# A change to a kernel

A Trainium2 kernel in Tile for eight cores. Each change is traced through the code before it is run; then its result is given, and at the end why.

## The reference

~~~python
import numpy as np
import jax
import jax.numpy as jnp
def _softmax(x, axis=-1):
    return jax.nn.softmax(x, axis=axis)
def _gelu(x):
    return jax.nn.gelu(x, approximate=True)
def _silu(x):
    return jax.nn.silu(x)
def _sigmoid(x):
    return jax.nn.sigmoid(x)
def _layernorm(x, axis=-1, eps=1e-05):
    m = jnp.mean(x, axis=axis, keepdims=True)
    v = jnp.var(x, axis=axis, keepdims=True)
    return (x - m) / jnp.sqrt(v + eps)
def _scatter_add(tgt, idx, src, axis=0):
    return tgt.at[idx].add(src)
def _segment_sum(src, seg, n):
    return jax.ops.segment_sum(src, seg, n)
kernel_name = 'mk_sandwich_d1_jaxref_r8_87afa9'
def setup_float32(seed: int=0):
    np.random.seed(seed)
    _w = jnp.asarray
    def _L0_attn_setup():
        import jax, jax.numpy as jnp
        import numpy as np
        from jax import lax
        D_MODEL = 128
        N_HEADS = 8
        D_HEAD = 64
        D_INNER = N_HEADS * D_HEAD
        B, T = (4, 512)
        LN_EPS = 1e-05
        NORM_EPS = 1e-12
        key = jax.random.key(0)
        ks = jax.random.split(key, 6)
        s_proj = (2.0 / (D_MODEL + D_INNER)) ** 0.5
        x = jax.random.normal(ks[0], (B, T, D_MODEL), jnp.float32)
        Wq = jax.random.normal(ks[1], (D_MODEL, D_INNER), jnp.float32) * s_proj
        Wk = jax.random.normal(ks[2], (D_MODEL, D_INNER), jnp.float32) * s_proj
        Wv = jax.random.normal(ks[3], (D_MODEL, D_INNER), jnp.float32) * s_proj
        Wa = jax.random.normal(ks[4], (D_MODEL, D_INNER), jnp.float32) * s_proj
        ba = jnp.full((D_INNER,), 3.0, jnp.float32)
        Wo = jax.random.normal(ks[5], (D_INNER, D_MODEL), jnp.float32) * s_proj
        gamma = jnp.ones((D_MODEL,), jnp.float32)
        beta = jnp.zeros((D_MODEL,), jnp.float32)
        return {'x': x, 'Wq': Wq, 'Wk': Wk, 'Wv': Wv, 'Wa': Wa, 'ba': ba, 'Wo': Wo, 'gamma': gamma, 'beta': beta}
    _L0_attn_in = _L0_attn_setup()
    def _L0_ffn_setup():
        import jax, jax.numpy as jnp
        import numpy as np
        B, S, D = (1, 256, 128)
        E, K, F = (8, 2, 176)
        NS = 2
        SCALE = 2.5
        def _swiglu_mlp(x, wg, wu, wd):
            return jax.nn.silu(x @ wg) * (x @ wu) @ wd
        key = jax.random.key(0)
        ks = jax.random.split(key, 8)
        s = 0.02
        return {'hidden_states': jax.random.normal(ks[0], (B, S, D), jnp.float32), 'gate_w': jax.random.normal(ks[1], (E, D), jnp.float32) * s, 'w_gate': jax.random.normal(ks[2], (E, D, F), jnp.float32) * s, 'w_up': jax.random.normal(ks[3], (E, D, F), jnp.float32) * s, 'w_down': jax.random.normal(ks[4], (E, F, D), jnp.float32) * s, 'sw_gate': jax.random.normal(ks[5], (D, F * NS), jnp.float32) * s, 'sw_up': jax.random.normal(ks[6], (D, F * NS), jnp.float32) * s, 'sw_down': jax.random.normal(ks[7], (F * NS, D), jnp.float32) * s}
    _L0_ffn_in = _L0_ffn_setup()
    _d = {'L0_attn_x': _L0_attn_in['x'], 'L0_attn_Wq': _L0_attn_in['Wq'], 'L0_attn_Wk': _L0_attn_in['Wk'], 'L0_attn_Wv': _L0_attn_in['Wv'], 'L0_attn_Wa': _L0_attn_in['Wa'], 'L0_attn_ba': _L0_attn_in['ba'], 'L0_attn_Wo': _L0_attn_in['Wo'], 'L0_attn_gamma': _L0_attn_in['gamma'], 'L0_attn_beta': _L0_attn_in['beta'], 'L0_ffn_gate_w': _L0_ffn_in['gate_w'], 'L0_ffn_w_gate': _L0_ffn_in['w_gate'], 'L0_ffn_w_up': _L0_ffn_in['w_up'], 'L0_ffn_w_down': _L0_ffn_in['w_down'], 'L0_ffn_sw_gate': _L0_ffn_in['sw_gate'], 'L0_ffn_sw_up': _L0_ffn_in['sw_up'], 'L0_ffn_sw_down': _L0_ffn_in['sw_down']}
    _x0 = _d['L0_attn_x']
    _d['L0_attn_x'] = jax.random.normal(jax.random.fold_in(jax.random.key(0), 1), (8, 1024, 128), dtype=_x0.dtype)
    del _x0
    return _d
def reference_float32(L0_attn_x, L0_attn_Wq, L0_attn_Wk, L0_attn_Wv, L0_attn_Wa, L0_attn_ba, L0_attn_Wo, L0_attn_gamma, L0_attn_beta, L0_ffn_gate_w, L0_ffn_w_gate, L0_ffn_w_up, L0_ffn_w_down, L0_ffn_sw_gate, L0_ffn_sw_up, L0_ffn_sw_down):
    def _L0_attn_ref(x, Wq, Wk, Wv, Wa, ba, Wo, gamma, beta):
        import jax, jax.numpy as jnp
        import numpy as np
        from jax import lax
        D_MODEL = 128
        N_HEADS = 8
        D_HEAD = 64
        D_INNER = N_HEADS * D_HEAD
        B, T = (4, 512)
        LN_EPS = 1e-05
        NORM_EPS = 1e-12
        Bx, Tx, _ = x.shape
        residual = x
        mu = jnp.mean(x, axis=-1, keepdims=True)
        var = jnp.var(x, axis=-1, keepdims=True)
        xn = (x - mu) / jnp.sqrt(var + LN_EPS) * gamma + beta
        def heads(y):
            return jnp.moveaxis(y.reshape(Bx, Tx, N_HEADS, D_HEAD), 1, 0)
        q = heads(xn @ Wq)
        k = heads(xn @ Wk)
        v = heads(xn @ Wv)
        alpha = jax.nn.sigmoid(heads(xn @ Wa + ba))
        knorm = jnp.linalg.norm(k, axis=-1, keepdims=True)
        k = k / jnp.maximum(knorm, NORM_EPS)
        def step(S, inp):
            q_t, k_t, v_t, a_t = inp
            S = a_t[..., None] * S + k_t[..., None] * v_t[..., None, :]
            o_t = jnp.einsum('bhji,bhj->bhi', S, q_t)
            return (S, o_t)
        S0 = jnp.zeros((Bx, N_HEADS, D_HEAD, D_HEAD), x.dtype)
        _, outs = lax.scan(step, S0, (q, k, v, alpha))
        out = jnp.moveaxis(outs, 0, 1).reshape(Bx, Tx, D_INNER) @ Wo
        return out + residual
    def _L0_ffn_ref(hidden_states, gate_w, w_gate, w_up, w_down, sw_gate, sw_up, sw_down):
        import jax, jax.numpy as jnp
        import numpy as np
        B, S, D = (1, 256, 128)
        E, K, F = (8, 2, 176)
        NS = 2
        SCALE = 2.5
        def _swiglu_mlp(x, wg, wu, wd):
            return jax.nn.silu(x @ wg) * (x @ wu) @ wd
        identity = hidden_states
        x = hidden_states.reshape(-1, hidden_states.shape[-1])
        T = x.shape[0]
        logits = x.astype(jnp.float32) @ gate_w.astype(jnp.float32).T
        scores = jax.nn.softmax(logits, axis=-1)
        topk_w, topk_i = jax.lax.top_k(scores, K)
        topk_w = topk_w / (topk_w.sum(-1, keepdims=True) + 1e-20) * SCALE
        combine = jnp.zeros((T, E), jnp.float32).at[jnp.arange(T)[:, None], topk_i].set(topk_w)
        g = jax.nn.silu(jnp.einsum('td,edf->etf', x, w_gate)) * jnp.einsum('td,edf->etf', x, w_up)
        expert_out = jnp.einsum('etf,efd->etd', g, w_down)
        y = jnp.einsum('te,etd->td', combine, expert_out).astype(x.dtype)
        y = y.reshape(identity.shape)
        return y + _swiglu_mlp(identity, sw_gate, sw_up, sw_down)
    x = L0_attn_x
    x = x + _layernorm(_L0_attn_ref(_layernorm(x, axis=-1), L0_attn_Wq, L0_attn_Wk, L0_attn_Wv, L0_attn_Wa, L0_attn_ba, L0_attn_Wo, L0_attn_gamma, L0_attn_beta), axis=-1)
    x = x + _layernorm(_L0_ffn_ref(_layernorm(x, axis=-1), L0_ffn_gate_w, L0_ffn_w_gate, L0_ffn_w_up, L0_ffn_w_down, L0_ffn_sw_gate, L0_ffn_sw_up, L0_ffn_sw_down), axis=-1)
    return x
_drawn_inputs = setup_float32
def setup_float32(seed=0):
    import zlib
    import numpy as np
    out = dict(_drawn_inputs(seed))
    spreads = {'L0_attn_ba': (3.0, 0.2), 'L0_attn_gamma': (1.0, 0.2), 'L0_attn_beta': (0.0, 0.1)}
    factors = {}
    for name, (base, spread) in spreads.items():
        noise = np.random.default_rng([zlib.crc32(name.encode()), seed]).standard_normal(out[name].shape)
        drawn = base * np.exp(spread * noise) if base else spread * noise
        out[name] = jnp.asarray(drawn.astype(out[name].dtype))
    for name, factor in factors.items():
        out[name] = (out[name] * factor).astype(out[name].dtype)
    return out
def setup_inputs():
    return {k: jnp.asarray(v).astype(jnp.bfloat16) for k, v in setup_float32(0).items()}
def reference(**inputs):
    out = reference_float32(**{k: v.astype(jnp.float32) for k, v in inputs.items()})
    return jax.tree.map(lambda v: v.astype(jnp.bfloat16), out)
~~~

## The kernel

This version passes the check below.

~~~python
from contextlib import ExitStack
import concourse.bass as bass
import concourse.tile as tile
from concourse import mybir
BF = mybir.dt.bfloat16
F32 = mybir.dt.float32
FH = mybir.dt.float16
ALU = mybir.AluOpType
ACT = mybir.ActivationFunctionType
AX = mybir.AxisListType
PE = mybir.EngineType.PE
T = 1024
D = 128
DH = 64
NC = 8
E = 8
LN_EPS = 1e-5
GROUP = [list(range(8))]
ROWS = [128, 128, 96] + [128] * 11
def input_shard_spec():
    return {"L0_attn_x": (("core_a", "core_b", "hbm"), None, None)}
def kernel(tc, ins, outs):
    nc = tc.nc
    out = outs[0]
    V, S, G, P = nc.vector, nc.scalar, nc.gpsimd, nc.tensor
    def bc(ap, shape):
        return ap.broadcast_to(shape)
    with (
        tc.sbuf_pool(name="const", bufs=1) as cst,
        tc.sbuf_pool(name="work", bufs=1) as wk,
        tc.psum_pool(name="ps", bufs=1) as ps,
        ExitStack() as stack,
    ):
        wide = [stack.enter_context(tc.psum_pool(name="wide", bufs=1))]
        def big(name, dtype=F32, shape=None):
            return wide[0].tile(shape or [128, 1024], dtype, name=name, tag="big", bufs=3)
        def single(name, tag, dtype=F32, shape=None):
            return wide[0].tile(shape or [128, 512], dtype, name=name, tag=tag, bufs=3 if tag == "g" else 2)
        def small(name, dtype=F32, shape=None):
            return ps.tile(shape or [128, 512], dtype, name=name, tag="small", bufs=2)
        x = cst.tile([128, NC, D], BF, name="x")
        gam = cst.tile([128, 1], BF, name="gam")
        bet = cst.tile([128, 1], BF, name="bet")
        wz = cst.tile([128, 512], BF, name="wz")
        bap = cst.tile([128, 512], BF, name="bap")
        ws = {n: cst.tile([128, 512], BF, name=n) for n in ("Wa", "Wk", "Wq", "Wv")}
        wo = cst.tile([128, 4, 128], BF, name="wo")
        gw = cst.tile([E, D], BF, name="gw")
        wg = cst.tile([128, 14, 128], BF, name="wg")
        wu = cst.tile([128, 14, 128], BF, name="wu")
        wd = cst.tile([128, 14, 128], BF, name="wd")
        def load_inputs():
            V.memset(wz[:], 0.0)
            V.memset(bap[:], 0.0)
            xsrc = ins["L0_attn_x"][0, :, :].rearrange("(h p c) d -> p h c d", h=2, p=128)
            nc.sync.dma_start(out=x[:, 0:4, :], in_=xsrc[:, 0, :, :])
            nc.scalar.dma_start(out=x[:, 4:8, :], in_=xsrc[:, 1, :, :])
            nc.sync.dma_start(out=gam[:], in_=ins["L0_attn_gamma"][:].unsqueeze(1))
            nc.sync.dma_start(out=bet[:], in_=ins["L0_attn_beta"][:].unsqueeze(1))
            nc.sync.dma_start(out=ws["Wa"][:], in_=ins["L0_attn_Wa"][:, :])
            nc.sync.dma_start(out=bap[0:1, :], in_=ins["L0_attn_ba"][:].unsqueeze(0))
            for n in ("Wk", "Wq", "Wv"):
                nc.sync.dma_start(out=ws[n][:], in_=ins["L0_attn_" + n][:, :])
            nc.sync.dma_start(out=wo[:], in_=ins["L0_attn_Wo"][:, :].rearrange("(h p) d -> p h d", p=128))
            nc.sync.dma_start(out=gw[:], in_=ins["L0_ffn_gate_w"][:, :])
        def load_ffn():
            sd = ins["L0_ffn_sw_down"]
            ed = ins["L0_ffn_w_down"].rearrange("e f d -> f e d")
            nc.sync.dma_start(out=wd[:, 0:2, :], in_=sd[0:256, :].rearrange("(a f) d -> f a d", a=2))
            nc.sync.dma_start(out=wd[0:96, 2, :], in_=sd[256:352, :])
            nc.sync.dma_start(out=wd[:, 3:11, :], in_=ed[0:128, :, :])
            for t in range(3):
                nc.sync.dma_start(out=wd[:, 11 + t, :], in_=ins["L0_ffn_w_down"][:, 128 + 16 * t:144 + 16 * t, :])
            for w, sn, en in ((wg, "sw_gate", "w_gate"), (wu, "sw_up", "w_up")):
                s_ = ins["L0_ffn_" + sn]
                e_ = ins["L0_ffn_" + en].rearrange("e d f -> d e f")
                nc.sync.dma_start(out=w[:, 0:2, :], in_=s_[:, 0:256].rearrange("d (a f) -> d a f", a=2))
                nc.sync.dma_start(out=w[:, 2, 0:96], in_=s_[:, 256:352])
                nc.sync.dma_start(out=w[:, 3:11, :], in_=e_[:, :, 0:128])
                for t in range(3):
                    nc.sync.dma_start(out=w[:, 11 + t, :].rearrange("d (e j) -> d e j", e=E), in_=e_[:, :, 128 + 16 * t:144 + 16 * t])
        ident = cst.tile([128, 128], BF, name="ident")
        idh = cst.tile([128, 128], FH, name="idh")
        nidh = cst.tile([128, 128], FH, name="nidh")
        tri = cst.tile([128, 128], BF, name="tri")
        trc = cst.tile([128, 128], BF, name="trc")
        row0 = cst.tile([128, 128], BF, name="row0")
        ones2 = cst.tile([128, 2], BF, name="ones2")
        mhalf = cst.tile([128, 8], F32, name="mhalf")
        epsc = cst.tile([128, 1], F32, name="epsc")
        gamf = cst.tile([128, 1], F32, name="gamf")
        betf = cst.tile([128, 1], F32, name="betf")
        def constants():
            G.memset(ident[:], 0.0)
            G.affine_select(out=ident[:], in_=ident[:], compare_op=ALU.not_equal, fill=1.0, base=0,
                            pattern=[[-1, 128]], channel_multiplier=1)
            G.memset(tri[:], 1.0)
            G.affine_select(out=tri[:], in_=tri[:], compare_op=ALU.is_ge, fill=0.0, base=0,
                            pattern=[[1, 128]], channel_multiplier=-1)
            V.memset(mhalf[:], -0.5)
            V.memset(ones2[:], 0.0)
            V.memset(ones2[0:64, 0:1], 1.0)
            V.memset(ones2[64:128, 1:2], 1.0)
            V.memset(row0[:], 0.0)
            V.memset(row0[0:1, :], 1.0)
            V.memset(epsc[:], LN_EPS)
            V.tensor_copy(idh[:], ident[:])
            V.tensor_scalar(out=nidh[:], in0=ident[:], scalar1=-0.5, scalar2=None, op0=ALU.mult)
        def late_constants():
            V.tensor_scalar(out=trc[:], in0=tri[:], scalar1=-0.5, scalar2=None, op0=ALU.add)
            for hp in range(4):
                V.memset(Dg[hp][:, 0:1], 0.0)
            G.memset(wd[96:128, 2, :], 0.0)
        st = wk.tile([128, NC, 6], F32, name="st")
        mv = wk.tile([128, NC, 2], F32, name="mv")
        ve = wk.tile([128, 2, NC], F32, name="ve")
        rs = wk.tile([128, 2, NC], F32, name="rs")
        xc = wk.tile([128, NC, D], F32, name="xc")
        z = wk.tile([128, NC, D], FH, name="z")
        xa = wk.tile([128, NC, D], FH, name="xa")
        xnT = wk.tile([128, T], FH, name="xnT")
        sp = wk.tile([128, NC, 512], BF, name="sp")
        Sl = [wk.tile([128, DH, 3], FH, name=f"Sl{hp}") for hp in range(4)]
        Su = [wk.tile([128, DH, 4], FH, name=f"Su{hp}") for hp in range(4)]
        oT = wk.tile([128, 4, T], FH, name="oT")
        ss = wk.tile([128, 3, NC], F32, name="ss")
        rr = wk.tile([128, 3, NC], F32, name="rr")
        x1c = wk.tile([128, NC, D], F32, name="x1c")
        x1 = wk.tile([128, NC, D], F32, name="x1")
        hb = wk.tile([128, NC, D], FH, name="hb")
        hT = wk.tile([128, T], FH, name="hT")
        junk = wk.tile([128, 128], F32, name="junk")
        cw = wk.tile([128, NC, E], BF, name="cw")
        cT = wk.tile([E, T], BF, name="cT")
        cd = nc.dram_tensor("cdram", [E, T], BF)
        cb = wk.tile([128, E, T], BF, name="cb")
        woc = cst.tile([128, 4, 128], FH, name="woc")
        wdc = cst.tile([128, 14, 128], BF, name="wdc")
        gwT = cst.tile([128, E], BF, name="gwT")
        PIECES = [(0, 0, 4), (1, 0, 2), (1, 2, 2)]
        res = [wk.tile([128, n, D], BF, name=f"res{k}") for k, (_, _, n) in enumerate(PIECES)]
        allr = [wk.tile([128, 8, n, D], BF, name=f"allr{k}") for k, (_, _, n) in enumerate(PIECES)]
        def ln_stats(c):
            V.bn_stats(out=st[:, c, :], in_=x[:, c, :])
        def ln_rs(a, n, on_act):
            sl = slice(a, a + n)
            for c in range(a, a + n):
                V.bn_aggr(out=mv[:, c, :], in_=st[:, c, :])
            V.tensor_scalar(out=ve[:, 0, sl], in0=mv[:, sl, 1], scalar1=1.0 + LN_EPS, scalar2=LN_EPS * LN_EPS,
                            op0=ALU.mult, op1=ALU.add)
            if on_act:
                S.activation(out=ve[:, 0, sl], in_=ve[:, 0, sl], func=ACT.Ln)
                S.activation(out=rs[:, 0, sl], in_=ve[:, 0, sl], func=ACT.Exp, scale=-0.5)
            else:
                G.tensor_tensor(out=rs[:, 0, sl], in0=ve[:, 0, sl], in1=mhalf[:, 0:n], op=ALU.pow)
        def ln_z(c, eng):
            eng.tensor_scalar(out=z[:, c, :], in0=x[:, c, :], scalar1=mv[:, c, 0:1], scalar2=rs[:, 0, c:c + 1],
                              op0=ALU.subtract, op1=ALU.mult)
        zp = {}
        def ln_t(c):
            if c % 2 == 0:
                zp[c // 2] = small("zp", FH, [128, 256])
            P.transpose(zp[c // 2][:, (c % 2) * 128:(c % 2 + 1) * 128], z[:, c, :], idh[:])
        def ln_evac(h, j, on_act):
            o = xnT[:, h * 512:(h + 1) * 512].rearrange("d (p c) -> d c p", c=4)[:, 2 * j:2 * j + 2, :]
            i = zp[2 * h + j][:].rearrange("d (c p) -> d c p", c=2)
            if on_act:
                S.activation(out=o, in_=i, func=ACT.Identity, scale=gamf[:], bias=betf[:])
            else:
                V.tensor_scalar(out=o, in0=i, scalar1=gamf[:], scalar2=betf[:], op0=ALU.mult, op1=ALU.add)
        def gates(c):
            ap_ = big("aps", shape=[128, 2, 512])
            for i in range(2):
                P.matmul(ap_[:, i, :], xnT[:, (c + i) * 128:(c + i + 1) * 128], ws["Wa"][:], start=True, stop=False)
                P.matmul(ap_[:, i, :], row0[:], bap[:], start=False, stop=True)
            S.activation(out=sp[:, c:c + 2, :], in_=ap_[:], func=ACT.Softplus, scale=-1.0)
        def proj_half(t, w, hp, i):
            P.matmul(t[:, i * 512:(i + 1) * 512], ws[w][:, hp * 128:(hp + 1) * 128], xnT[:, i * 512:(i + 1) * 512],
                     start=True, stop=True)
        def proj(w, hp, name):
            t = big(name)
            for i in range(2):
                proj_half(t, w, hp, i)
            return t
        sq01 = [wk.tile([128, T], BF, name=f"sq{hp}", tag="sq", bufs=4) for hp in range(2)]
        sq23 = wk.tile([128, 2, T], BF, name="sq23", tag="ek", bufs=2)
        sq = [sq01[0][:], sq01[1][:], sq23[:, 0, :], sq23[:, 1, :]]
        def ksquare(hp, kp, eng):
            kc = wk.tile([128, T], BF, name="kc", tag="ktT", bufs=2)
            V.tensor_copy(kc[:], kp[:])
            eng.tensor_tensor(out=sq[hp], in0=kc[:], in1=kc[:], op=ALU.mult)
        kc0 = wk.tile([128, T], BF, name="kc", tag="ktT", bufs=2)
        def ksquare_half(i):
            t, c = small("knh"), slice(i * 512, (i + 1) * 512)
            P.matmul(t[:], ws["Wk"][:, 0:128], xnT[:, c], start=True, stop=True)
            V.tensor_copy(kc0[:, c], t[:])
            V.tensor_tensor(out=sq01[0][:, c], in0=kc0[:, c], in1=kc0[:, c], op=ALU.mult)
        def ksquare23_mm(i):
            t = big("kn", shape=[128, 2, 512])
            for j in range(2):
                P.matmul(t[:, j, :], ws["Wk"][:, (2 + j) * 128:(3 + j) * 128], xnT[:, i * 512:(i + 1) * 512], start=True, stop=True)
            return t
        def ksquare23(i, t, on_act):
            if on_act:
                S.activation(out=sq23[:, :, i * 512:(i + 1) * 512], in_=t[:], func=ACT.Square)
            else:
                kc = wk.tile([128, 2, 512], BF, name="kc", tag="ktT", bufs=2)
                V.tensor_copy(kc[:], t[:])
                G.tensor_tensor(out=sq23[:, :, i * 512:(i + 1) * 512], in0=kc[:], in1=kc[:], op=ALU.mult)
        lnr = {}
        nps = {}
        def norms_mm(hps):
            np_ = small("nps")[:, 0:16 * len(hps)].rearrange("p (c n) -> p c n", c=NC)
            nps[hps[0]] = np_
            for j, hp in enumerate(hps):
                for c in range(NC):
                    P.matmul(np_[:, c, 2 * j:2 * j + 2], sq[hp][:, c * 128:(c + 1) * 128], ones2[:], start=True, stop=True,
                             skip_group_check=True)
        def norms_ln(hps):
            nrm = wk.tile([128, NC, 2 * len(hps)], F32, name=f"nrm{hps[0]}")
            ln = wk.tile([128, NC, 2 * len(hps)], FH, name=f"lnr{hps[0]}")
            V.tensor_scalar(out=nrm[:], in0=nps[hps[0]], scalar1=1e-24, scalar2=None, op0=ALU.max)
            S.activation(out=ln[:], in_=nrm[:], func=ACT.Ln)
            for j, hp in enumerate(hps):
                lnr[hp] = ln[:, :, 2 * j:2 * j + 2]
        qt = [wk.tile([128, T], BF, name=f"qt{hp}") for hp in range(4)]
        kt = [wk.tile([128, T], BF, name=f"kt{hp}") for hp in range(4)]
        vv = [wk.tile([128, NC, 2, DH], FH, name=f"v{hp}") for hp in range(4)]
        Dg = [wk.tile([128, NC], F32, name=f"Dg{hp}") for hp in range(4)]
        l1s, lbs, eqs, eks, kTs = {}, {}, {}, {}, {}
        def decay_sum(hp):
            l1s[hp] = big("l1")
            for c in range(NC):
                P.matmul(l1s[hp][:, c * 128:(c + 1) * 128], sp[:, c, hp * 128:(hp + 1) * 128], trc[:], start=(c % 4 == 0), stop=False,
                         skip_group_check=True)
        def norm_spread(hp, eng):
            lbs[hp] = wk.tile([128, NC, 2, DH], FH, name="lb", tag="sq", bufs=4)
            eng.tensor_copy(lbs[hp][:], bc(lnr[hp].unsqueeze(3), [128, NC, 2, DH]))
        def decay_q(hp):
            eqs[hp] = wk.tile([128, T], F32, name="eq", bufs=2)
            S.activation(out=eqs[hp][:], in_=l1s[hp][:], func=ACT.Exp, scale=-1.0)
        def decay_acc(hp):
            for c in range(NC):
                P.matmul(l1s[hp][:, c * 128:(c + 1) * 128], lbs[hp][:, c, :, :], nidh[:], start=False, stop=True,
                         skip_group_check=True)
        def decay_k(hp):
            eks[hp] = wk.tile([128, T], F32, name="ek", bufs=2)
            S.activation(out=eks[hp][:], in_=l1s[hp][:], func=ACT.Exp)
        def chunk_decay(hp):
            G.tensor_tensor(out=Dg[hp][:, 1:NC], in0=eqs[hp][:, 127:T - 128:128], in1=eqs[hp][:, 255:T:128], op=ALU.mult)
        qps = {}
        def q_mm(hp):
            qps[hp] = proj("Wq", hp, "qp")
        def q_dve(hp):
            V.tensor_tensor(out=qt[hp][:], in0=qps[hp][:], in1=eqs[hp][:], op=ALU.mult)
        kps = {}
        def k_mm(hp):
            kps[hp] = proj("Wk", hp, "kp")
        def k_dve(hp):
            V.tensor_tensor(out=kt[hp][:], in0=kps[hp][:], in1=eks[hp][:], op=ALU.mult)
        def vproj(hp):
            hs = slice(hp * 128, (hp + 1) * 128)
            vp = big("vp", shape=[128, NC, 2, DH])
            for c in range(NC):
                P.matmul(vp[:, c, :, :], xnT[:, c * 128:(c + 1) * 128], ws["Wv"][:, hs], start=True, stop=True)
            S.activation(out=vv[hp][:], in_=vp[:], func=ACT.Copy)
        tps = {}
        def ktrans(hp):
            ktrans_mm(hp)
            ktrans_copy(hp)
        def ktrans_mm(hp):
            tp = small("tp", BF, [128, NC, 128])
            for c in range(NC):
                P.transpose(tp[:, c, :], kt[hp][:, c * 128:(c + 1) * 128], ident[:])
            tps[hp] = tp
        def ktrans_copy(hp):
            tp = tps[hp]
            kTs[hp] = wk.tile([128, NC, 128], BF, name="ktT", tag="ktT", bufs=2)
            S.activation(out=kTs[hp][:], in_=tp[:], func=ACT.Copy)
        Dbs = {}
        def spread_decay(hp):
            Dbs[hp] = wk.tile([128, DH, NC - 1], F32, name="Db", bufs=4)
            G.tensor_copy(Dbs[hp][:], bc(Dg[hp][:, 0:NC - 1].unsqueeze(1), [128, DH, NC - 1]))
        ups = {}
        def states(hp):
            up = small("up", shape=[128, DH, NC - 1])
            for c in range(NC - 1):
                for e in range(2):
                    P.matmul(up[64 * e:64 * e + 64, :, c], kTs[hp][:, c, 64 * e:64 * e + 64], vv[hp][:, c, e, :],
                             start=True, stop=True, skip_group_check=True)
            ups[hp] = up
        def states_scan(hp):
            Db, up = Dbs[hp], ups[hp]
            Sh = wk.tile([128, DH, NC - 1], F32, name="Sh", bufs=2)
            V.tensor_tensor_scan(out=Sh[:].rearrange("p i c -> p (i c)"), data0=Db[:].rearrange("p i c -> p (i c)"),
                                 data1=up[:].rearrange("p i c -> p (i c)"), initial=0.0, op0=ALU.mult, op1=ALU.add)
            for t, a, b in ((Sl, 0, 3), (Su, 3, 7)):
                eng = V if hp == 3 and a == 0 else G
                eng.tensor_tensor(out=t[hp][:], in0=Sh[:, :, a:b],
                                  in1=bc(Dg[hp][:, a + 1:b + 1].unsqueeze(1), [128, DH, b - a]), op=ALU.mult)
        Ats = {}
        def scores(hp, h, pool_mask=False):
            sc = big("sc", shape=[128, 2, 4, 128])
            for i in range(4):
                c = 4 * h + i
                for e in range(2):
                    P.matmul(sc[:, e, i, :], kt[hp][64 * e:64 * e + 64, c * 128:(c + 1) * 128],
                             qt[hp][64 * e:64 * e + 64, c * 128:(c + 1) * 128], start=True, stop=True)
            At = wk.tile([128, 2, 4, 128], FH, name="At", bufs=5)
            Ats[hp, h] = At
            a8, s8 = At[:].rearrange("p e c t -> p (e c) t"), sc[:].rearrange("p e c t -> p (e c) t")
            if pool_mask:
                Af = wk.tile([128, 8, 128], F32, name="Af", tag=("ek" if hp == 2 else "eq"), bufs=2)
                S.activation(out=Af[:], in_=s8, func=ACT.Copy)
                G.affine_select(out=a8, in_=Af[:], compare_op=ALU.is_ge, fill=0.0, base=0, pattern=[[0, 8], [1, 128]],
                                channel_multiplier=-1)
            else:
                V.tensor_tensor(out=a8, in0=s8, in1=bc(tri[:].unsqueeze(1), [128, 8, 128]), op=ALU.mult)
        ops_ = {}
        def outputs(hp, h, alloc=None):
            op_, At = (alloc or small)("op", shape=[128, 4, 128]), Ats[hp, h]
            op_ = op_ if alloc else op_[:]
            ops_[hp, h] = op_
            first = [True, True]
            for i in range(4):
                c = 4 * h + i
                for e in range(2):
                    P.matmul(op_[64 * e:64 * e + 64, i, :], vv[hp][:, c, e, :], At[:, e, i, :],
                             start=first[e], stop=(c == 0), skip_group_check=True)
                    first[e] = False
            for c in range(max(1, 4 * h), 4 * h + 4):
                for e in range(2):
                    sb = Sl[hp][64 * e:64 * e + 64, :, c - 1] if c < 4 else Su[hp][64 * e:64 * e + 64, :, c - 4]
                    P.matmul(op_[64 * e:64 * e + 64, c % 4, :], sb,
                             qt[hp][64 * e:64 * e + 64, c * 128:(c + 1) * 128],
                             start=False, stop=True, skip_group_check=True)
        def out_copy(hp, h):
            S.activation(out=oT[:, hp, h * 512:(h + 1) * 512], in_=ops_[hp, h], func=ACT.Copy)
        wm = wk.tile([128, 18], F32, name="wm")
        def row_means(src, a, b, o):
            V.tensor_reduce(out=wm[:, o + a:o + b], in_=src[:, a:b, :], axis=AX.X, op=ALU.add)
        tsum = wk.tile([128, 10, 64], F32, name="tsum")
        def row_means_pool():
            G.tensor_tensor(out=tsum[:], in0=wd[:, 4:14, 0:64], in1=wd[:, 4:14, 64:128], op=ALU.add)
            w = 32
            while w > 1:
                G.tensor_tensor(out=tsum[:, :, 0:w], in0=tsum[:, :, 0:w], in1=tsum[:, :, w:2 * w], op=ALU.add)
                w //= 2
            G.tensor_tensor(out=wm[:, 8:18].unsqueeze(2), in0=tsum[:, :, 0:1], in1=tsum[:, :, 1:2], op=ALU.add)
        def center(dst, src, a, b, o):
            G.tensor_scalar(out=wm[:, o + a:o + b], in0=wm[:, o + a:o + b], scalar1=1.0 / D, scalar2=None, op0=ALU.mult)
            G.tensor_tensor(out=dst[:, a:b, :], in0=src[:, a:b, :], in1=bc(wm[:, o + a:o + b].unsqueeze(2), [128, b - a, 128]),
                            op=ALU.subtract)
        def residuals():
            G.tensor_scalar(out=ve[:, 1, :], in0=mv[:, :, 1], scalar1=LN_EPS, scalar2=None, op0=ALU.add)
            G.tensor_scalar(out=va[:], in0=mv[:, :, 1], scalar1=1.0 + LN_EPS, scalar2=None, op0=ALU.add)
            G.tensor_tensor(out=xc[:], in0=x[:], in1=bc(mv[:, :, 0:1], [128, NC, D]), op=ALU.subtract)
        def residual_rs():
            S.activation(out=ve[:, 1, :], in_=ve[:, 1, :], func=ACT.Ln)
            S.activation(out=rs[:, 1, :], in_=ve[:, 1, :], func=ACT.Exp, scale=-0.5)
        def residual_xa():
            G.tensor_tensor(out=xa[:], in0=xc[:], in1=bc(rs[:, 1, :].unsqueeze(2), [128, NC, D]), op=ALU.mult)
        def rsq(k, h, on_act, a=0, n=4):
            sl = slice(4 * h + a, 4 * h + a + n)
            if on_act:
                S.activation(out=ss[:, k, sl], in_=ss[:, k, sl], func=ACT.Ln, bias=epsc[:])
                S.activation(out=rr[:, k, sl], in_=ss[:, k, sl], func=ACT.Exp, scale=-0.5)
            else:
                G.tensor_scalar(out=ss[:, k, sl], in0=ss[:, k, sl], scalar1=LN_EPS, scalar2=None, op0=ALU.add)
                G.tensor_tensor(out=rr[:, k, sl], in0=ss[:, k, sl], in1=mhalf[:, 0:n], op=ALU.pow)
        def mean_sq(k, c, src):
            S.activation(out=junk[:], in_=src, func=ACT.Square, scale=float(D) ** -0.5, accum_out=ss[:, k, c:c + 1])
        rps, ms = {}, {}
        def rp(h, i):
            return rps[h, i // 2][:, i % 2, :]
        def mid_wo(h, hps, blocks=range(4)):
            for i in blocks:
                if 0 in hps and i % 2 == 0:
                    if h == 1 and i == 2:
                        rps[h, 1] = wide[0].tile([128, 2, 128], F32, name="rpb", tag="y", bufs=1)
                    else:
                        rps[h, i // 2] = (big if h == 0 and i == 2 else small)("rp", shape=[128, 2, 128])
                if 0 in hps:
                    P.matmul(rp(h, i), idh[:], xa[:, 4 * h + i, :], start=(i % 2 == 0), stop=False, skip_group_check=True)
            for hp in hps:
                for i in blocks:
                    P.matmul(rp(h, i), oT[:, hp, h * 512 + i:(h + 1) * 512:4], woc[:, hp, :], start=False, stop=(hp == 3),
                             skip_group_check=True)
        dots = wk.tile([128, NC], F32, name="dots")
        jd = wk.tile([128, 128], F32, name="jd")
        va = wk.tile([128, NC], F32, name="va")
        r1 = wk.tile([128, NC], F32, name="r1")
        def mid_sq(h, i):
            mean_sq(0, 4 * h + i, rp(h, i))
        def mid_dot(h, i):
            c = 4 * h + i
            V.tensor_tensor_reduce(out=jd[:], in0=rp(h, i), in1=xc[:, c, :], scale=2.0 / D, scalar=0.0,
                                   op0=ALU.mult, op1=ALU.add, accum_out=dots[:, c:c + 1])
        def mid_sums(h, p=0, q=4):
            for a, b in ((0, 2), (1, 3), (2, 0), (3, 1))[p:q]:
                mid_sq(h, a)
                mid_dot(h, b)
        def mid_q(h, eng):
            sl = slice(4 * h, 4 * h + 4)
            if eng is V:
                V.scalar_tensor_tensor(out=dots[:, sl], in0=rr[:, 0, sl], scalar=-LN_EPS, in1=dots[:, sl], op0=ALU.mult, op1=ALU.add)
                mid_x1(h, 0)
                V.tensor_tensor(out=dots[:, sl], in0=dots[:, sl], in1=rr[:, 0, sl], op=ALU.mult)
                mid_x1(h, 1)
                V.tensor_tensor(out=dots[:, sl], in0=dots[:, sl], in1=va[:, sl], op=ALU.add)
                S.activation(out=ss[:, 1, sl], in_=dots[:, sl], func=ACT.Ln)
                S.activation(out=rr[:, 1, sl], in_=ss[:, 1, sl], func=ACT.Exp, scale=-0.5)
                mid_x1(h, 2)
                mid_x1(h, 3)
            else:
                G.tensor_scalar(out=r1[:, sl], in0=rr[:, 0, sl], scalar1=-LN_EPS, scalar2=None, op0=ALU.mult)
                G.tensor_tensor(out=dots[:, sl], in0=r1[:, sl], in1=dots[:, sl], op=ALU.add)
                G.tensor_tensor(out=dots[:, sl], in0=dots[:, sl], in1=rr[:, 0, sl], op=ALU.mult)
                G.tensor_tensor(out=dots[:, sl], in0=dots[:, sl], in1=va[:, sl], op=ALU.add)
                G.tensor_tensor(out=rr[:, 1, sl], in0=dots[:, sl], in1=mhalf[:, 0:4], op=ALU.pow)
        def mid_x1(h, i):
            c = 4 * h + i
            V.scalar_tensor_tensor(out=x1c[:, c, :], in0=rp(h, i), scalar=rr[:, 0, c:c + 1], in1=xc[:, c, :],
                                   op0=ALU.mult, op1=ALU.add)
        hps_ = {}
        def mid_hb(h, i, on_act):
            c = 4 * h + i
            if on_act:
                S.activation(out=hb[:, c, :], in_=x1c[:, c, :], func=ACT.Copy, scale=rr[:, 1, c:c + 1])
            else:
                V.tensor_scalar(out=hb[:, c, :], in0=x1c[:, c, :], scalar1=rr[:, 1, c:c + 1], scalar2=None, op0=ALU.mult)
        def mid_t(h, i):
            if h not in hps_:
                hps_[h] = small("hp", FH, [128, 512])
            P.transpose(hps_[h][:, i * 128:(i + 1) * 128], hb[:, 4 * h + i, :], idh[:])
        def mid_ht(h, on_act):
            if on_act:
                S.activation(out=hT[:, h * 512:(h + 1) * 512], in_=hps_[h][:], func=ACT.Copy)
            else:
                V.tensor_copy(hT[:, h * 512:(h + 1) * 512], hps_[h][:])
        def mid_res(h):
            sl = slice(4 * h, 4 * h + 4)
            G.tensor_tensor(out=x1[:, sl, :], in0=x1c[:, sl, :], in1=bc(mv[:, sl, 0:1], [128, 4, D]), op=ALU.add)
        def mid_logits(h):
            ms[h] = small("lp")
            lp = ms[h][:, 0:32].rearrange("p (c e) -> p c e", c=4)
            for i in range(4):
                P.matmul(lp[:, i, :], hT[:, h * 512 + i * 128:h * 512 + (i + 1) * 128], gwT[:], start=True, stop=True,
                         skip_group_check=True)
        us, mks, xes = {}, {}, {}
        def new_xe(h, e):
            xes[h, e] = wk.tile([128, 512], BF, name="xe", bufs=10)
            return xes[h, e]
        def mid_route(h):
            sl = slice(4 * h, 4 * h + 4)
            lp = ms[h][:, 0:32].rearrange("p (c e) -> p c e", c=4)
            m8 = wk.tile([128, 4, 8], F32, name=f"m8_{h}")
            for i in range(4):
                V.max(out=m8[:, i, :], in_=lp[:, i, :])
            sm = wk.tile([128, 4, 1], F32, name=f"sm{h}")
            u = wk.tile([128, 4, E], F32, name=f"u{h}")
            mk = wk.tile([128, 4, E], F32, name=f"mk{h}")
            V.tensor_tensor(out=sm[:], in0=m8[:, :, 0:1], in1=m8[:, :, 1:2], op=ALU.add)
            V.scalar_tensor_tensor(out=u[:], in0=lp, scalar=-2.0, in1=bc(sm[:], [128, 4, E]), op0=ALU.mult, op1=ALU.add)
            V.tensor_tensor(out=mk[:], in0=lp, in1=bc(m8[:, :, 1:2], [128, 4, E]), op=ALU.is_ge)
            V.tensor_scalar(out=mk[:], in0=mk[:], scalar1=1.25, scalar2=None, op0=ALU.mult)
            us[h], mks[h] = u, mk
        def mid_route2(h):
            sl = slice(4 * h, 4 * h + 4)
            u, mk = us[h], mks[h]
            S.activation(out=u[:], in_=u[:], func=ACT.Tanh, scale=-0.5)
            V.scalar_tensor_tensor(out=cw[:, sl, :], in0=u[:], scalar=1.0, in1=mk[:], op0=ALU.add, op1=ALU.mult)
        def spread_cw(h, e):
            t = single("cbp", "u" if e == 1 else "g", shape=[128, 4, 128])
            for i in range(4):
                P.matmul(t[:, i, :], bc(cw[:, 4 * h + i, e:e + 1], [128, 128]), ident[:], start=True, stop=True)
            return t
        def copy_cw(h, e, t):
            S.activation(out=cb[:, e, h * 512:(h + 1) * 512].rearrange("p (i t) -> p i t", i=4), in_=t[:], func=ACT.Copy)
        def scale_x_direct(h, e, t):
            V.tensor_tensor(out=new_xe(h, e)[:].rearrange("p (i t) -> p i t", i=4),
                            in0=hT[:, h * 512:(h + 1) * 512].rearrange("p (i t) -> p i t", i=4), in1=t[:], op=ALU.mult)
        cbp = {}
        def mid_cast(h, on_act, parts):
            ts = slice(h * 512, (h + 1) * 512)
            cp = ms[h][0:E, 128:384].bitcast(BF)
            for i in range(4):
                P.transpose(cp[:, i * 128:(i + 1) * 128], cw[:, 4 * h + i, :], ident[:])
            if on_act:
                S.activation(out=cT[:, ts], in_=cp, func=ACT.Copy)
            else:
                V.tensor_copy(cT[:, ts], cp)
            nc.sync.dma_start(out=cd[:, ts], in_=cT[:, ts])
            for a, b in parts:
                if a is None:
                    cbp[h] = wk.tile([128, 512], BF, name="cbp", bufs=2)
                    nc.sync.dma_start(out=cbp[h][:], in_=cd[:, ts].unsqueeze(1).broadcast_to([E, 16, 512]))
                else:
                    nc.sync.dma_start(out=cb[:, a:b, ts], in_=cd[a:b, ts].unsqueeze(0).broadcast_to([128, b - a, 512]))
        yps, hhs = {}, {}
        def ffn_begin(h):
            if h == 0:
                yps[0] = small("yp", shape=[128, 4, 128])
        def yp(h, i):
            return yps[0][:, i, :] if h == 0 else yps[1][i // 2][:, i % 2, :]
        def res_at(h, i):
            return res[0][:, i, :] if h == 0 else res[1 + i // 2][:, i % 2, :]
        def scale_x(h, e, eng):
            ts = slice(h * 512, (h + 1) * 512)
            eng.tensor_tensor(out=new_xe(h, e)[:], in0=hT[:, ts], in1=cb[:, e, ts], op=ALU.mult)
        def ffn_gate(h, f, a=0, w=512, mid=None):
            ts = slice(h * 512 + a, h * 512 + a + w)
            n = ROWS[f]
            sg = wk.tile([128, 512], BF, name="sgp" if f >= 11 else "sg", bufs=3 if f >= 11 else 5)
            g = single("g", "g")
            P.matmul(g[0:n, 0:w], wg[:, f, 0:n], hT[:, ts], start=True, stop=True)
            if mid:
                mid()
            S.activation(out=sg[0:n, 0:w], in_=g[0:n, 0:w], func=ACT.Silu)
            return sg
        def scale_g(sg, h):
            G.tensor_tensor(out=sg[:], in0=sg[:], in1=cbp[h][:], op=ALU.mult)
        def ffn_lin(h, f, a=0, w=512):
            ts = slice(h * 512 + a, h * 512 + a + w)
            n = ROWS[f]
            u = single("u", "g" if h == 1 and f in (8, 10) else "u")
            x_ = xes[h, f - 3][:, a:a + w] if 3 <= f < 11 else hT[:, ts]
            P.matmul(u[0:n, 0:w], wu[:, f, 0:n], x_, start=True, stop=True)
            return u
        def ffn_mul(h, f, sg, u, a=0, w=512):
            n = ROWS[f]
            hh = wk.tile([128, 512], BF, name="hh", bufs=4)
            if h == 1 and (f >= 11 or f >= 7 and a == 0):
                ub = wk.tile([128, 512], BF, name="ub", bufs=2)
                S.activation(out=ub[:, 0:w], in_=u[:, 0:w], func=ACT.Copy)
                u = ub
            V.tensor_tensor(out=hh[0:n, 0:w], in0=u[0:n, 0:w], in1=sg[0:n, 0:w], op=ALU.mult)
            hhs[h, f, a] = hh
        def ffn_up(h, f, a=0, w=512):
            sg = ffn_gate(h, f, a, w)
            ffn_mul(h, f, sg, ffn_lin(h, f, a, w), a, w)
        def ffn_down(h, f, a=0, w=512):
            n = ROWS[f]
            for i in range(w // 128):
                P.matmul(yp(h, a // 128 + i), hhs[h, f, a][0:n, i * 128:(i + 1) * 128], wdc[0:n, f, :],
                         start=(f == 0 and (i == 0 or (h == 1 and i == 2))), stop=(f == (13 if h == 0 else 10)), skip_group_check=True)
        def ffn_ss(h, i):
            mean_sq(2, 4 * h + i, yp(h, i))
        def ffn_res(h, i):
            c = 4 * h + i
            V.scalar_tensor_tensor(out=res_at(h, i), in0=yp(h, i), scalar=rr[:, 2, c:c + 1], in1=x1[:, c, :],
                                   op0=ALU.mult, op1=ALU.add)
        with tc.manual_schedule():
            load_inputs()
            S.preload_act_table_set("natural_log_exp_and_others")
            constants()
            sink = big("sink")
            def warm(n):
                for _ in range(n):
                    P.matmul(sink[:, 0:512], wz[:, 0:128], wz[:], start=True, stop=True)
            warm(9)
            for c in range(4):
                ln_stats(c)
            ln_rs(0, 4, True)
            S.preload_act_table_set("softplus")
            ln_stats(4)
            ln_stats(5)
            for c in range(4):
                ln_z(c, V)
                ln_t(c)
            V.tensor_copy(gamf[:], gam[:])
            V.tensor_copy(betf[:], bet[:])
            ln_evac(0, 0, False)
            ln_evac(0, 1, True)
            warm(3)
            ln_rs(4, 2, False)
            ln_stats(6)
            ln_stats(7)
            ln_rs(6, 2, False)
            gates(0)
            for c in (4, 5):
                ln_z(c, V)
                ln_t(c)
            gates(2)
            for c in (6, 7):
                ln_z(c, V)
                ln_t(c)
            ln_evac(1, 0, False)
            ln_evac(1, 1, False)
            kp0 = ksquare23_mm(0)
            ksquare_half(0)
            late_constants()
            residuals()
            load_ffn()
            row_means_pool()
            ksquare23(0, kp0, True)
            gates(4)
            gt = small("gt", BF, [128, E])
            P.transpose(gt[:], gw[:], ident[0:E, 0:E])
            V.tensor_copy(gwT[:], gt[:])
            row_means(wo, 0, 4, 0)
            gates(6)
            ksquare_half(1)
            kn1 = proj("Wk", 1, "kn")
            decay_sum(0)
            norms_mm([0])
            kp1 = ksquare23_mm(1)
            S.preload_act_table_set("natural_log_exp_and_others")
            norms_ln([0])
            norm_spread(0, G)
            decay_q(0)
            ksquare(1, kn1, V)
            ksquare23(1, kp1, True)
            q_mm(0)
            norms_mm([1])
            norms_ln([1])
            norm_spread(1, G)
            center(wdc, wd, 5, 14, 4)
            q_dve(0)
            decay_acc(0)
            decay_k(0)
            k_mm(0)
            k_dve(0)
            decay_sum(1)
            decay_q(1)
            chunk_decay(0)
            spread_decay(0)
            chunk_decay(1)
            vproj(0)
            row_means(wd, 0, 4, 4)
            decay_acc(1)
            decay_k(1)
            q_mm(1)
            ktrans_mm(0)
            q_dve(1)
            k_mm(1)
            norms_mm([2, 3])
            norms_ln([2, 3])
            norm_spread(2, G)
            norm_spread(3, G)
            spread_decay(1)
            ktrans_copy(0)
            k_dve(1)
            scores(0, 0)
            for i in range(1, 4):
                if i < 3:
                    decay_sum(i + 1)
                    decay_q(i + 1)
                    chunk_decay(i + 1)
                if i == 1:
                    residual_rs()
                if i == 3:
                    ktrans(3)
                    scores(3, 0)
                states(i - 1)
                states_scan(i - 1)
                vproj(i)
                if i < 3:
                    decay_acc(i + 1)
                    decay_k(i + 1)
                    q_mm(i + 1)
                    q_dve(i + 1)
                    k_mm(i + 1)
                if i >= 2:
                    outputs(i - 2, 0)
                    out_copy(i - 2, 0)
                if i < 3:
                    spread_decay(i + 1)
                if i == 1:
                    residual_xa()
                if i == 2:
                    center(woc, wo, 0, 4, 0)
                    center(wdc, wd, 0, 5, 4)
                if i < 3:
                    ktrans(i)
                    k_dve(i + 1)
                    scores(i, 0)
            scores(1, 1, True)
            states(3)
            states_scan(3)
            outputs(2, 0)
            out_copy(2, 0)
            scores(2, 1, True)
            scores(3, 1, True)
            mid_wo(0, [0, 1, 2], (0, 1))
            scores(0, 1)
            outputs(3, 0)
            out_copy(3, 0)
            mid_wo(0, [0, 1, 2], (2, 3))
            mid_wo(0, [3])
            mid_sums(0)
            rsq(0, 0, True)
            outputs(0, 1)
            out_copy(0, 1)
            op11 = big("op", shape=[128, 4, 128])
            outputs(1, 1, lambda name, shape: op11[:])
            out_copy(1, 1)
            op21 = big("op", shape=[128, 4, 128])
            outputs(2, 1, lambda name, shape: op21[:])
            mid_q(0, V)
            out_copy(2, 1)
            outputs(3, 1)
            out_copy(3, 1)
            S.preload_act_table_set("silu_and_others")
            hps_[0] = small("hp", FH, [128, 512])
            def warm_t(n):
                for _ in range(n):
                    P.transpose(hps_[0][:, 384:512], idh[:], idh[:])
            warm_t(10)
            for i in range(4):
                mid_hb(0, i, False)
                mid_t(0, i)
            mid_ht(0, False)
            mid_res(0)
            mid_logits(0)
            stack.close()
            wide[0] = stack.enter_context(tc.psum_pool(name="ffn", bufs=1, reuse_waits="tile"))
            ffn_begin(0)
            sg = ffn_gate(0, 0)
            u = ffn_lin(0, 0)
            mid_route(0)
            mid_route2(0)
            ffn_mul(0, 0, sg, u)
            ffn_up(0, 1)
            mid_wo(1, [0, 1, 2, 3], (2, 3))
            mid_cast(0, True, [(4, 5), (5, 6), (6, 8), (None, None)])
            t0, t1 = spread_cw(0, 0), spread_cw(0, 1)
            scale_x_direct(0, 0, t0)
            scale_x_direct(0, 1, t1)
            ffn_up(0, 2)
            t2 = spread_cw(0, 2)
            copy_cw(0, 2, t2)
            sg = ffn_gate(0, 3)
            u = ffn_lin(0, 3)
            t3 = spread_cw(0, 3)
            copy_cw(0, 3, t3)
            scale_x(0, 2, V)
            scale_x(0, 3, G)
            ffn_mul(0, 3, sg, u)
            mid_wo(1, [0, 1, 2, 3], (0, 1))
            mid_sums(1, 0, 2)
            ffn_down(0, 0)
            tiles = [(0, f, 0, 512) for f in (0, 1, 2, 3, 4, 5, 6, 7, 8, 11, 9, 12, 10, 13)]
            tiles += [(1, f, 0, 512) for f in (0, 1, 2, 3, 4, 5, 6, 11, 12, 13)]
            tiles += [(1, f, a, 256) for a in (0, 256) for f in (7, 8, 9, 10)]
            todo, gated = {}, {}
            def at(n, fn, *args):
                todo.setdefault(n, []).append((fn, args))
            mids = {8: [(mid_route2, (1,))]}
            at(2, scale_x, 0, 4, V)
            at(1, mid_sums, 1, 2, 4)
            at(1, rsq, 0, 1, False)
            at(1, mid_q, 1, G)
            at(2, scale_x, 0, 5, V)
            for i in range(4):
                at(3 + i // 2, mid_x1, 1, i)
                at(5 + i // 2, mid_hb, 1, i, True)
            at(7, mid_logits, 1)
            at(7, mid_route, 1)
            at(8, mid_res, 1)
            at(9, mid_cast, 1, True, [(2, 4), (None, None), (4, 8)])
            def direct1(e):
                scale_x_direct(1, e, spread_cw(1, e))
            def gate_packed(h, f):
                gated[h, f, 0, 512] = ffn_gate(h, f)
            def gate_wide(h, f):
                sg = ffn_gate(h, f)
                for a in (0, 256):
                    gated[h, f, a, 256] = sg[:, a:a + 256]
            for f in range(7, 11):
                at(11 + f, gate_wide, 1, f)
            def scale_packed(h, f):
                scale_g(gated[h, f, 0, 512], h)
            at(9, direct1, 0)
            at(12, gate_packed, 1, 11)
            at(10, direct1, 1)
            at(15, gate_packed, 1, 12)
            at(16, gate_packed, 1, 13)
            at(16, scale_packed, 1, 12)
            at(16, scale_packed, 1, 13)
            at(16, scale_x, 1, 7, G)
            for n, f in ((3, 11), (4, 12), (7, 13)):
                at(n, gate_packed, 0, f)
                at(n, scale_packed, 0, f)
                if f == 11:
                    at(3, scale_x, 0, 6, G)
                    at(4, scale_x, 0, 7, G)
            at(14, scale_x, 1, 2, V)
            at(14, scale_x, 1, 3, G)
            for e, n in ((4, 18), (5, 19), (6, 20)):
                at(n, scale_x, 1, e, V)
            for i in range(4):
                at(14, ffn_ss, 0, i)
                at(17, ffn_res, 0, i)
            at(14, rsq, 2, 0, False)
            at(14, scale_packed, 1, 11)
            for i in range(2):
                at(28 + i, ffn_ss, 1, i)
                at(30, ffn_res, 1, i)
            at(29, rsq, 2, 1, False, 0, 2)
            last = len(tiles) - 1
            lins = {}
            def mid_h1(n):
                lins[tiles[n + 2]] = ffn_lin(*tiles[n + 2])
                for i in range(4):
                    mid_t(1, i)
                mid_ht(1, True)
            for n in range(1, last + 1):
                if n == 7:
                    gated[tiles[10]] = ffn_gate(*tiles[10], mid=lambda: mid_h1(n))
                elif n + 3 <= last and tiles[n + 3][3] == 512 and tiles[n + 3] not in gated:
                    gated[tiles[n + 3]] = ffn_gate(*tiles[n + 3])
                for m in [n + 2] if n < 20 else [n + 2, n + 3] if n == 20 else [n + 3]:
                    if not 4 <= m <= last:
                        continue
                    t = tiles[m]
                    u = lins.get(t) or ffn_lin(*t)
                    for fn, args in mids.get(n, []):
                        fn(*args)
                    ffn_mul(t[0], t[1], gated[t], u, *t[2:])
                if n == 13:
                    yps[1] = [small("yp1", shape=[128, 2, 128]), wide[0].tile([128, 2, 128], F32, name="yp2", tag="y", bufs=1)]
                ffn_down(*tiles[n])
                for fn, args in todo.get(n, []):
                    fn(*args)
            for i in (2, 3):
                ffn_ss(1, i)
            rsq(2, 1, False, 2, 2)
            for i in (2, 3):
                ffn_res(1, i)
        with tc.collective(replica_groups=GROUP, shared_outs=[a[:] for a in allr], sems=len(PIECES)) as cc:
            for k in range(len(PIECES)):
                inc = cc.remote_dma_broadcast_einops(allr[k][:], res[k][:], remote_sem=cc.sems[k], repeat="R p c d -> S p R c d")
                cc.wait_inc(cc.sems[k], inc, acquire=[allr[k][:]])
        for k, (h, a, n) in enumerate(PIECES):
            dst = out[:, h * 512:(h + 1) * 512, :].rearrange("r (p c) d -> p r c d", c=4)
            for q in range(2):
                (nc.sync, nc.scalar if k == len(PIECES) - 1 else nc.sync)[q].dma_start(out=dst[:, 4 * q:4 * q + 4, a:a + n, :], in_=allr[k][:, 4 * q:4 * q + 4, :, :])
~~~

## The check

Each version is built for the chip and then run in the instruction-level simulator with its race detector on. The run must end, and the outputs must be finite and agree with the reference within bounds. A version can fail by a data race, a semaphore race, a deadlock, NaN or inf, wrong values, a read of memory that it has not written, or a refusal by the build. The simulator fills memory that was never written with NaN and refuses most reads of bytes that still belong to an earlier tile. Tile gives a tile its slot at its first write; tiles of one tag take their slots in the order in which the code first writes them, while other ready work may be reordered; a deadlock over slots is found when the kernel is built.

## Change 1, to the kernel above

~~~diff
--- before.py
+++ after.py
@@ -267,16 +267,19 @@
         tps = {}
         def ktrans(hp):
             ktrans_mm(hp)
-            ktrans_copy(hp)
+            ktrans_copy(hp, hp < 3)
         def ktrans_mm(hp):
             tp = small("tp", BF, [128, NC, 128])
             for c in range(NC):
                 P.transpose(tp[:, c, :], kt[hp][:, c * 128:(c + 1) * 128], ident[:])
             tps[hp] = tp
-        def ktrans_copy(hp):
+        def ktrans_copy(hp, on_dve=False):
             tp = tps[hp]
             kTs[hp] = wk.tile([128, NC, 128], BF, name="ktT", tag="ktT", bufs=2)
-            S.activation(out=kTs[hp][:], in_=tp[:], func=ACT.Copy)
+            if on_dve:
+                V.tensor_copy(kTs[hp][:], tp[:])
+            else:
+                S.activation(out=kTs[hp][:], in_=tp[:], func=ACT.Copy)
         Dbs = {}
         def spread_decay(hp):
             Dbs[hp] = wk.tile([128, DH, NC - 1], F32, name="Db", bufs=4)
@@ -310,9 +313,10 @@
             Ats[hp, h] = At
             a8, s8 = At[:].rearrange("p e c t -> p (e c) t"), sc[:].rearrange("p e c t -> p (e c) t")
             if pool_mask:
-                Af = wk.tile([128, 8, 128], F32, name="Af", tag=("ek" if hp == 2 else "eq"), bufs=2)
-                S.activation(out=Af[:], in_=s8, func=ACT.Copy)
-                G.affine_select(out=a8, in_=Af[:], compare_op=ALU.is_ge, fill=0.0, base=0, pattern=[[0, 8], [1, 128]],
+                b = 2 * ((hp + h) % 2)
+                Af = cb[:, b:b + 2, :].rearrange("p a t -> p (a t)").bitcast(F32).rearrange("p (c t) -> p c t", c=8)
+                S.activation(out=Af, in_=s8, func=ACT.Copy)
+                G.affine_select(out=a8, in_=Af, compare_op=ALU.is_ge, fill=0.0, base=0, pattern=[[0, 8], [1, 128]],
                                 channel_multiplier=-1)
             else:
                 V.tensor_tensor(out=a8, in0=s8, in1=bc(tri[:].unsqueeze(1), [128, 8, 128]), op=ALU.mult)
@@ -674,7 +678,7 @@
                 if i < 3:
                     ktrans(i)
                     k_dve(i + 1)
-                    scores(i, 0)
+                    scores(i, 0, True)
             scores(1, 1, True)
             states(3)
             states_scan(3)
~~~

### Trace

1. The hunks, in order.
 - `ktrans` calls `ktrans_copy(hp, hp < 3)`. `ktrans_copy` gains `on_dve=False`, and with it true `V.tensor_copy(kTs[hp][:], tp[:])` replaces the ScalarE copy. It touches PSUM tag "small" and SBUF tag "ktT".
 - In `scores`, `Af` is no longer a tile of tag "ek" or "eq". It is now a float32 view of `cb[:, b:b + 2, :]`, with `b = 2 * ((hp + h) % 2)`.
 - In the loop `scores(i, 0)` becomes `scores(i, 0, True)`, for i = 1, 2. It touches "big", "At" and `cb`.

2. Which transposes move? `ktrans(i)` runs for i = 1 and 2, and `ktrans(3)` at i = 3. Pair 0 uses `ktrans_copy(0)` with the default, so it stays on ScalarE, as does pair 3 since `3 < 3` is false. Pairs 1 and 2 go to VectorE.
 The operand `tp` is bf16 [128, 8, 128], 2048 bytes, one PSUM bank. The Trainium skill's PSUM page lets VectorE read PSUM in any dtype at an element-aligned address. The output is bf16 in SBUF, so the 4-byte rule for PSUM writes does not apply. Legal.

3. Can the moved copy form a cycle over "small" or "ktT"? At i = 1 the code order is `ktrans_mm(1)` on TensorE, the VectorE copy, `k_dve(2)` on VectorE, then `scores(1, 0, True)`. The copy needs only the eight transposes of `kt[1]`, and `kt[1]` was written by `k_dve(1)` before the loop.
 The slot order in "ktT" is the kc tiles, then kTs 0, 1, 2, 3, with two slots. kTs[2] at i = 2 takes the slot of kTs[0], whose reader `states(0)` stands in i = 1. kTs[3] at i = 3 takes that of kTs[1], read by `states(1)` in i = 2. Every release precedes its reuse in the code, and `tp` is released by the copy at the same place as before. No cycle arises here.

4. Does the view fit? `cb` is bf16 [128, 8, 1024]. Two rows are 2 * 1024 = 2048 bf16, 4096 bytes, or 1024 float32, which splits as c = 8 and t = 128. The two rows are contiguous within a partition, so merging `(a t)` leaves unit step.
 The starts are b = 0 at byte 0 and b = 2 at byte 4096 of the tile, both multiples of 4. Dim 0 remains the 128 partitions. The shape matches `s8`, which is `(e c) t` = 8 by 128, and `a8`.

5. Which half does each call use? (1,0): 1 % 2 = 1, b = 2. (2,0): b = 0. (1,1): 2 % 2 = 0, b = 0. (2,1): 3 % 2 = 1, b = 2. (3,1): 4 % 2 = 0, b = 0. `(0,0)`, `(3,0)` and `(0,1)` keep the VectorE mask.
 The reuses are (2,0) to (1,1), then (1,1) to (3,1) in b = 0, and (1,0) to (2,1) in b = 2.

6. Can ScalarE overwrite a half before GpSimd has masked it? For (2,0) to (1,1), the ScalarE copy of (1,1) precedes `outputs(2, 0)` in the code, so the score data path gives no order by itself.
 Both accesses go through the same tile `cb` with the same byte range and the same float32 view, so Tile's tile access history sees a write after a read and puts a wait on the copy. The earlier separate tiles needed a release instead. The affine_select stands earlier in the code and does not depend on (1,1), so the wait is met. The same argument covers (1,1) to (3,1). This suspicion closes on the named tile in both accesses.

7. Do the later uses of `cb` collide? Rows 2 and 3 are written by `copy_cw(0, 2, t2)` and `copy_cw(0, 3, t3)`, columns 0 to 511, and by the `mid_cast(1, ...)` DMA of part (2, 4), columns 512 to 1023. Parts of rows 4 to 7 never meet the scratch, and rows 0 and 1 have no other user.
 `copy_cw(0, 2)` also depends on `cw`, hence on the logits, `hT`, `mid_sums(0)` and the h = 0 outputs. On ScalarE it stands behind `out_copy(2, 1)`, which needs At(2,1), the result of the last mask reading rows 2 and 3. So that write is ordered twice over. The half-1 DMA follows later still and overlaps in the same tile.

8. Can any reader of `cb` take stale scores as weights? `scale_x(0, 2)` reads row 2, columns 0 to 511, after `copy_cw(0, 2)`; row 3 likewise. Expert rows 4 to 7 come from DMA. For h = 1, `scale_x(1, 2)` and `(1, 3)` at n = 14 follow the DMA issued at n = 9. Experts 0 and 1 go through `scale_x_direct` from PSUM. Every read range has a fresh writer after the scratch.

9. What does dropping `Af` from "eq" and "ek" change? Those tiles came after all four eq and ek tiles, and had the same 4096 bytes, so the tag size and earlier slot turns are the same. eq2 takes eq0's slot after `q_dve(0)` and `chunk_decay(0)`; ek3 takes ek1's after `k_dve(1)`. `cb` existed with 16384 bytes, so space does not grow.

10. Does the mask on GpSimd for i = 1, 2 stall the queues? At i = 1 the order of "big" is l1(2), vp(1), qp(2), kp(2), sc(1,0). With three slots, l1(3), vp(2) and qp(3) follow in i = 2, and the one that takes the slot of sc(1,0) finds it released by the ScalarE copy already in the code.
 On GpSimd the select follows the `states_scan(0)` products, `spread_decay(2)` and `residual_xa`, none of which needs At(1,0). At has five slots: 00, 10, 20, 30, 11, then 21 in the slot of 00 after `outputs(0, 0)` in i = 2, 31 after `outputs(1, 0)` in i = 3, and 01 after `outputs(2, 0)`. Order holds.

11. Are the masked values equal? The select keeps elements where t minus partition is at least 0, the same triangle as `tri`. The copy keeps float32 and rounding to fp16 comes at the select, as it did after the multiply. GpSimd reads SBUF only, so its lack of a PSUM port is not met.

12. Weighing: no fault was found. The riskiest new access is the ScalarE copy of (1,1) into rows 0 and 1 while GpSimd may still read (2,0). It is closed by `Af = cb[:, b:b + 2, :]...` naming one tracked tile. A pass is forecast, the residue being how the builder treats the float32 view of a bf16 tile.

Verdict before the run: it passes the check (chance of passing: 88 in 100).

### Result

The version passed the check.

## Why change 1 passed

A near version produced NaN or inf:

~~~text
concourse.bass_interp.WorkerFailure: Worker process crashed during simulation: 1 (exit code 1), 2 (exit code 1), 3 (exit code 1), 4 (exit code 1), 5 (exit code 1), 6 (exit code 1), 7 (exit code 1), 8 (exit code 1)
Worker 1 raised bass_rust.NonfiniteError: At_611 has 7463 nonfinite elements, 5.693817138671875%
(The other workers' errors are in this exception's `raised`, and on stderr.)
~~~

From that version to this one:

~~~diff
--- before.py
+++ after.py
@@ -314,6 +314,8 @@
             a8, s8 = At[:].rearrange("p e c t -> p (e c) t"), sc[:].rearrange("p e c t -> p (e c) t")
             if pool_mask:
-                S.activation(out=a8, in_=s8, func=ACT.Copy)
-                G.affine_select(out=a8, in_=a8, compare_op=ALU.is_ge, fill=0.0, base=0, pattern=[[0, 8], [1, 128]],
+                b = 2 * ((hp + h) % 2)
+                Af = cb[:, b:b + 2, :].rearrange("p a t -> p (a t)").bitcast(F32).rearrange("p (c t) -> p c t", c=8)
+                S.activation(out=Af, in_=s8, func=ACT.Copy)
+                G.affine_select(out=a8, in_=Af, compare_op=ALU.is_ge, fill=0.0, base=0, pattern=[[0, 8], [1, 128]],
                                 channel_multiplier=-1)
             else:
~~~

The most fragile place is the masked half of the scores. `eqs` is `Exp` of `l1s` with `scale=-1.0` and `eks` is `Exp` with the opposite sign, so for key position after query position the product in `sc` holds a growing exponential. Inside the causal triangle it decays; outside it, it is only going to be thrown away, but it must exist as a number first.

The deciding rule comes from the code and the message: an intermediate must hold the values that the mask discards later. `At` is `FH` (float16). The near version's `S.activation(out=a8, in_=s8, func=ACT.Copy)` rounds unmasked scores into `At` before `affine_select` fills the discarded half with zero. The message fits: `At_611` has 7463 nonfinite of 128 × 1024 = 131072 elements, 5.69 %. The message names the tile and no instruction, but only these staging lines differ from the version that passed, where the same scores went through float32 without an error, so this copy's rounding to float16 overflowed.

The passing version writes `S.activation(out=Af, in_=s8, func=ACT.Copy)` to a float32 view of `cb`, and only `affine_select` narrows into `a8`, after the fill. The kernel before the change was protected by its `F32` tile `Af`. The shared bytes are safe because both halves are ranges of the one tile `cb`, whose accesses Tile orders.

On a chip. No chip run of this version is shown, and a pass in the simulator leaves that open.

The trace in hindsight. The forecast was right. Step 11 comes closest to the deciding point: "rounding to fp16 comes at the select". It uses that only for equal values and does not ask how large the discarded scores become, the risk the near version shows. Step 12 instead ranked the reuse of `cb` as riskiest; steps 6 and 7 closed it soundly, and the race-free run agrees. Recounted and correct: 4096 bytes for two `cb` rows, the halves b = 2, 0, 0, 2, 0, and the five `At` slots. The pass also settles the residue in step 12: the float32 view of the bf16 tile builds and runs in the simulator.

To carry over. When masking moves from a multiply on the PSUM scores to a copy followed by a select, check that the staging dtype holds the unmasked scores, including those to be discarded, and that narrowing to float16 happens only at the select.
